# A change to a kernel

A Trainium2 kernel in raw Bass. Each change is traced through the code before it is run; then its result is given, and at the end why.

## The inputs

From the reference program:

~~~python
kernel_name = 'mk_lm_tower_d1_tok_ids512_r4_6a2ec4'
~~~

The reference program's inputs, by name, type and shape:

~~~text
x: int32 [8, 256]
L0_tok_W: float32 [128, 50257]
L0_tok_b: float32 [128]
L0_attn_Lambda_re: float32 [64]
L0_attn_Lambda_im: float32 [64]
L0_attn_B: float32 [64, 128, 2]
L0_attn_C: float32 [128, 64, 2]
L0_attn_D: float32 [128]
L0_attn_log_step: float32 [64, 1]
L0_ffn_router_w: float32 [8, 128]
L0_ffn_router_b: float32 [8]
L0_ffn_fc1_w: float32 [8, 512, 128]
L0_ffn_fc1_b: float32 [8, 512]
L0_ffn_fc2_w: float32 [8, 128, 256]
L0_ffn_fc2_b: float32 [8, 128]
~~~

## The kernel

This version passes the check below. Parts that the changes do not touch are left out, as marked.

~~~python
from contextlib import ExitStack
import numpy as np
import concourse.bass as bass
from concourse import mybir
F32 = mybir.dt.float32
BF16 = mybir.dt.bfloat16
I32 = mybir.dt.int32
U32 = mybir.dt.uint32
ALU = mybir.AluOpType
ACT = mybir.ActivationFunctionType
AX = mybir.AxisListType
P = 128
D = 128
SEQ = 256
NT = 16
GT = 4
NG = NT // GT
GW = GT * P
TOKENS = NT * P
NE = 8
# ... lines 21 to 27 stand in the diff
NTILES = TOKENS * K // P + NE - 1
SKIP = 1 << 20
EPS = 1e-5
MAGIC = 1.5 * 2.0 ** 23
# ... lines 32 to 39 left out
TWO_PI_3 = 2 * PI - TWO_PI_1 - TWO_PI_2
EXP_TAYLOR = [1 / 5040, 1 / 720, 1 / 120, 1 / 24, 1 / 6, 1 / 2, 1.0, 1.0]
# ... lines 42 to 51 stand in the diff
        def bank(name, shape=(P, 512), dt=F32):
            return ctx.enter_context(nc.psum_tensor(name, list(shape), dt))
        def sem(name):
            return ctx.enter_context(nc.semaphore(name))
        sorted_rows = nc.dram_tensor("sorted_rows", [SORTED, ROW], F32)
        results = nc.dram_tensor("results", [K * TOKENS, D], F32)
# ... lines 58 to 61 left out
        bm = sb("bm", [P, 2, D])
        cm = sb("cm", [P, 2, D])
        rw_sb = sb("rw_sb", [P, NE])
# ... lines 65 to 71 stand in the diff
        bias3 = sb("bias3", [3, NE * WE], BF16)
        ones3 = sb("ones3", [3, P], BF16)
# ... lines 74 to 83 stand in the diff
        pad = sb("pad", [P, ROW])
        col = sb("col", [P, 40])
# ... lines 86 to 114 left out
        rows = sb("rows", [P, K, NT, ROW])
        xnT = sb("xnT", [P, GW])
        top8 = sb("top8", [P, GT, 8])
        arg8 = sb("arg8", [P, GT, 8], U32)
        pick = sb("pick", [P, K, GT, NE], BF16)
        picks = sb("picks", [P, NE])
# ... lines 121 to 143 stand in the diff
        ysb = [sb(f"ysb{i}", [P, D]) for i in range(NTILES)]
        yres = sb("yres", [P, K, NT, D])
        ysum = sb("ysum", [P, GW])
        banks = [bank(f"bank{i}") for i in range(8)]
        ps_uT, ps_v, ps_vs = banks[0:3]
        ps_y = banks[3:5]
        ps_xT = banks[5:7]
# ... lines 151 to 163 stand in the diff
        s_frac = sem("s_frac"); s_trig = sem("s_trig"); s_radius = sem("s_radius"); s_decay = sem("s_decay")
        s_bbar = sem("s_bbar"); s_bbarTp = sem("s_bbarTp"); s_bbarT = sem("s_bbarT"); s_cmat = sem("s_cmat")
        s_split = sem("s_split"); s_biasp = sem("s_biasp"); s_bias = sem("s_bias")
        s_n1 = sem("s_n1"); s_un = sem("s_un"); s_uTp = sem("s_uTp"); s_uT = sem("s_uT")
# ... lines 168 to 177 stand in the diff
        s_gt = sem("s_gt"); s_gw = sem("s_gw")
        s_ys = sem("s_ys")
        s_yl = [sem(f"s_yl{g}") for g in range(NG)]; s_fin = sem("s_fin"); s_out = sem("s_out")
# ... lines 181 to 185 left out
        def _(sp):
            sp.dma_start(tok_sb[:, :], tok).then_inc(s_tok, 16)
            sp.dma_start(prm[:, :], prm_in).then_inc(s_prm, 16)
            sp.dma_start(bm[:, :, :], b_mat).then_inc(s_bc, 16)
            sp.dma_start(cm[:, :, :], c_mat).then_inc(s_bc, 16)
# ... lines 191 to 198 stand in the diff
            sp.wait_ge(s_gath[NG - 1], 16 * GT)
            for e in range(NE):
                sp.wait_ge(s_bu, e + 1)
                sp.dma_start(w_sb[:, e * WE:(e + 1) * WE], w_all[:, e * WE:(e + 1) * WE]).then_inc(s_w, 16)
                if e == 3:
                    sp.wait_ge(s_biasp, 1)
                    for k in range(3):
                        sp.dma_start(bias3[k:k + 1, :].rearrange("o (e c) -> o e c", e=NE)[:, :, 0:D],
                                     bias_p[:, k, :]).then_inc(s_bias, 16)
            def tile_row(i):
# ... lines 209 to 220 stand in the diff
            for g in range(0, NG, 2):
                sp.wait_ge(s_fin, g + 1)
                sp.dma_start(group_rows(out_rows, g * GW), res[:, GT * g:GT * g + GT, :]).then_inc(s_out, 16)
            sp.wait_ge(s_out, 16 * NG)
        @block.gpsimd
        def _(pool):
            gp = nc.gpsimd
            def gather(g):
                for j in range(GT):
                    t = GT * g + j
                    gp.indirect_dma_start(res[:, t, :], None, emb_table,
                                          bass.IndirectOffsetOnAxis(ap=tok_sb[:, t:t + 1], axis=0)
                                          ).then_inc(s_gath[g], 16)
            gp.iota(ktab[:, :], [[1, SEQ + 1]], base=0, channel_multiplier=0,
# ... lines 235 to 241 stand in the diff
            pool.wait_ge(s_tok, 16)
            gather(0)
            gather(1)
            gp.memset(ones_b[:, :], 1.0).then_inc(s_pool, 1)
            gp.iota(iota_e[:, :, :], [[0, GT], [1, NE]], base=0, channel_multiplier=0,
                    allow_small_or_imprecise_dtypes=True).then_inc(s_pool, 1)
            gp.iota(seen[:, 0, :], [[REGION // P, NE]], base=1, channel_multiplier=0,
                    allow_small_or_imprecise_dtypes=True).then_inc(s_pool, 1)
            gp.memset(one_row[:, :], 1.0).then_inc(s_pool, 1)
# ... lines 251 to 270 stand in the diff
            gp.memset(pad[:, D:D + 1].bitcast(I32), SKIP).then_inc(s_const, 1)
            gp.memset(ones3[:, :], 1.0).then_inc(s_ones3, 1)
            pool.wait_ge(s_const, 3)
            pool.wait_ge(s_b2, 16)
            gp.tensor_copy(bias_p[:, 0, :], bias_f[:, :]).then_inc(s_split, 1)
            pool.wait_ge(s_split, 1)
            gp.tensor_tensor(bias_r[:, :], bias_f[:, :], bias_p[:, 0, :], ALU.subtract).then_inc(s_split, 1)
            pool.wait_ge(s_split, 2)
            gp.tensor_copy(bias_p[:, 1, :], bias_r[:, :]).then_inc(s_split, 1)
            pool.wait_ge(s_split, 3)
# ... lines 281 to 287 stand in the diff
                for j in range(GT):
                    for k in range(K):
# ... lines 290 to 305 stand in the diff
            n = [0]
            def begin(ins):
                ins.then_inc(s_dve, 1)
                n[0] += 1
            def settle():
                dve.wait_ge(s_dve, n[0])
            def step(ins):
                begin(ins)
                settle()
# ... lines 315 to 442 left out
            def add_gelu(g):
                for h in range(2):
                    dve.wait_ge(s_gel, 2 * g + h + 1)
                    t = GT * g + 2 * h
                    e = res[:, t:t + 2, :].rearrange("p j d -> p (j d)")
                    step(v.tensor_tensor(e, e, gel[:, h * SEQ:(h + 1) * SEQ], ALU.add))
                    for j in range(2 * h, 2 * h + 2):
                        begin(v.bn_stats(stats[:, j, :], res[:, GT * g + j, :]))
                settle()
                if g >= 2:
                    dve.wait_ge(s_xn, GT * (g - 1))
                scalars(1, g, s_n2)
# ... lines 455 to 474 left out
            def find_slots(g):
                dve.wait_ge(s_pos, g + 1)
                step(v.tensor_tensor(ptmp[:, :, :, :],
                                     ps_pos[:, None, :].to_broadcast([P, K, GT * NE])
                                     .rearrange("p k (j e) -> p k j e", e=NE),
                                     pick[:, :, :, :], ALU.mult))
                with nc.allow_low_precision(reason="row numbers are exact integers"):
# ... lines 482 to 487 stand in the diff
            radius_and_inverse()
            input_matrix()
# ... lines 490 to 497 left out
            find_slots(0)
            add_gelu(1)
# ... lines 500 to 575 stand in the diff
                if g >= 1:
                    dve.wait_ge(s_fin, g)
# ... lines 578 to 582 left out
        def _(act):
# ... lines 584 to 591 left out
            def normed_u(g):
                act.wait_ge(s_n1, 2 * g + 2)
                for j in range(GT):
                    if g >= 1:
                        act.wait_ge(s_uTp, g)
                    a.activation(un[:, j, :], res[:, GT * g + j, :], ACT.Identity,
                                 bias=nmr[:, 0, g % 2, j:j + 1], scale=rstd[:, 0, g % 2, j:j + 1]
# ... lines 599 to 604 left out
            def gelu(g):
                for h in range(2):
# ... lines 607 to 609 left out
                    a.activation(gel[:, h * SEQ:(h + 1) * SEQ], ps_y[h][:, 0:SEQ], ACT.Gelu_apprx_tanh
                                 ).then_inc(s_gel, 1)
            def normed_x(g):
                act.wait_ge(s_n2, 2 * g + 2)
                for j in range(GT):
                    a.activation(rows[:, 0, GT * g + j, 0:D], res[:, GT * g + j, :], ACT.Identity,
# ... lines 616 to 621 stand in the diff
                        act.wait_ge(s_lg, g)
                    a.copy(xnT[:, h * SEQ:(h + 1) * SEQ], ps_xT[h][:, 0:SEQ]).then_inc(s_xnT, 1)
            def second_rows(g):
                act.wait_ge(s_xn, GT * g + GT)
                q = slice(GT * g, GT * g + GT)
                a.copy(rows[:, 1, q, 0:D], rows[:, 0, q, 0:D]).then_inc(s_rows, 1)
# ... lines 628 to 631 left out
            a.activation(decay[:, :].rearrange("p (b t) -> p b t", b=2),
                         ktab[:, None, 0:SEQ].to_broadcast([P, 2, SEQ]), ACT.Identity,
                         bias=col[:, 31:32], scale=0.0).then_inc(s_decay, 1)
# ... lines 635 to 639 left out
            normed_u(3); copy_uT(3)
            normed_x(1); copy_xnT(1); second_rows(1)
# ... lines 642 to 661 stand in the diff
                q = slice(CHUNKS[c], CHUNKS[c + 1])
                a.activation(gate_t[:, q], xt[:, q, D + 1], ACT.Tanh, scale=0.5).then_inc(s_gt, 1)
# ... lines 664 to 671 stand in the diff
                gate(i)
                if i in CHUNKS:
# ... lines 674 to 681 stand in the diff
                act.dma_start(yres[:, 1, GT * g:GT * g + GT, :], group_rows(results, TOKENS + g * GW)).then_inc(s_yl[g], 16)
            for g in range(1, NG, 2):
# ... lines 684 to 686 left out
        def _(pe):
            te = nc.tensor
            def turn_u(g):
                if g >= 1:
                    pe.wait_ge(s_uT, g)
                for j in range(GT):
                    pe.wait_ge(s_un, GT * g + j + 1)
                    ins = te.transpose(ps_uT[:, j * P:(j + 1) * P], un[:, j, :], ident[:, :])
# ... lines 695 to 703 left out
            def outputs(g, h):
                if g == 0:
                    pe.wait_ge(s_cmat, 3)
                else:
                    pe.wait_ge(s_gel, 2 * g)
                pe.wait_ge(s_zrot, 2 * g + 2)
                for j in range(2 * h, 2 * h + 2):
                    q = ps_y[h][:, (j % 2) * P:(j % 2 + 1) * P]
                    te.matmul(q, zrot[:, 0, j * P:(j + 1) * P], cmat[:, 0, :], start=True, stop=False)
# ... lines 713 to 718 stand in the diff
                        pe.wait_ge(s_xnT, 2 * g)
                    for j in range(2):
                        pe.wait_ge(s_xn, GT * g + 2 * h + j + 1)
                        ins = te.transpose(ps_xT[h][:, j * P:(j + 1) * P], rows[:, 0, GT * g + 2 * h + j, 0:D],
                                           ident[:, :])
                    ins.then_inc(s_xTp, 1)
            def logits(g):
                if g == 0:
                    pe.wait_ge(s_rw, 32)
                    pe.wait_ge(s_const, 1)
                else:
                    pe.wait_ge(s_slot, g)
                    pe.wait_ge(s_diff, 2 * g)
                te.matmul(ps_lg, one_row[:, :], rb_row[:, None, :].to_broadcast([1, GT, NE]), start=True, stop=False)
                for j in range(GT):
                    pe.wait_ge(s_xnT, 2 * g + j // 2 + 1)
                    ins = te.matmul(ps_lg[:, j * NE:(j + 1) * NE], xnT[:, j * P:(j + 1) * P], rw_sb[:, :],
                                    start=False, stop=(j == GT - 1))
                ins.then_inc(s_lg, 1)
            def positions(g):
                pe.wait_ge(s_pick, g + 1)
                if g >= 1:
                    pe.wait_ge(s_slot, g)
                    pe.wait_ge(s_seen, g)
                else:
                    pe.wait_ge(s_const, 1)
                te.matmul(ps_pos, ones_b[:, :],
                          seen[:, g:g + 1, :].to_broadcast([P, GT, NE]), start=True, stop=False)
                for k in range(K):
                    for j in range(GT - 1):
                        te.matmul(ps_pos[:, (j + 1) * NE:GT * NE], ones_b[:, :],
                                  pick[:, k, j:j + 1, :].to_broadcast([P, GT - 1 - j, NE]), start=False, stop=False)
                for k in range(K):
                    ins = te.matmul(ps_pos, before[:, :], pick[:, k, :, :].rearrange("p j e -> p (j e)"),
                                    start=False, stop=(k == K - 1))
                ins.then_inc(s_pos, 1)
# ... lines 755 to 771 left out
            turn_u(3)
            turn_x(1)
# ... lines 774 to 847 stand in the diff
    exponent = np.where(i % 2 == 0, i, i + 1).astype(np.float32) / np.float32(D)
    angle = (at / np.power(np.float32(10000.0), exponent)).astype(np.float32)
    table = np.where(i % 2 == 0, np.cos(angle), np.sin(angle)).astype(np.float32)
    return np.ascontiguousarray(table.reshape(P // 2, GT, D))
def constant_columns():
    top = np.repeat(np.array([1.0, 0.0], np.float32), P // 2)
    fixed = [np.float32(PI / 2)] + [np.float32(c) for c in EXP_TAYLOR[1:] + ROOT_SERIES * GT]
    return np.concatenate([top[:, None], 1 - top[:, None], np.tile(np.array(fixed, np.float32), (P, 1))], axis=1)
def kernel(**inputs):
# ... lines 857 to 859 left out
    lay = np.ascontiguousarray
    def twice(a):
# ... lines 862 to 867 stand in the diff
        "emb_b": lay(x["L0_tok_b"]),
        "pos": positions_table(),
        "prm_in": lay(np.concatenate([
            twice(x["L0_attn_Lambda_re"]), twice(x["L0_attn_Lambda_im"]), twice(x["L0_attn_log_step"]),
            x["L0_attn_D"].reshape(-1, 1), constant_columns()], axis=1)),
        "b_mat": lay(np.concatenate([b_in, b_in])),
# ... lines 874 to 884 stand in the diff
    args = [nc.dram_tensor(name, a.shape, mybir.dt.from_np(a.dtype), kind="ExternalInput").ap()
            for name, a in arrays.items()]
# ... lines 887 to 889 left out
~~~

## The check

Each version is built for the chip and then run in the instruction-level simulator with its race detector on. The run must end, and the outputs must be finite and agree with the reference within bounds. A version can fail by a data race, a semaphore race, a deadlock, NaN or inf, wrong values, a read of memory that it has not written, or a refusal by the build. The simulator fills memory that was never written with NaN and refuses most reads of bytes that still belong to an earlier tile. The race detector takes semaphore waits and drains, with what follows from them, as order. Queue order serves between TensorE's matmuls and transposes, except in the row-tile case below; on another engine it does not order a compute instruction's write after an earlier compute instruction's read, whatever the distance. It also counts as data races, when nothing orders them, two engines on one PSUM bank and 32-partition quadrant, reads included; two matmuls from different row tiles of one tiling mode into one bank and quadrant; and two Pool instructions in which different Q7 cores both read or both write the same 16 partitions, the cores being counted from each operand's start partition. A wait on an engine's compute instruction covers its earlier compute instructions. Most reads of SBUF or PSUM bytes last written under another tensor's name are refused, padding included.

## Change 1, to the kernel above

~~~diff
--- before.py
+++ after.py
@@ -21,7 +21,8 @@
 XE = NE + 1
 K = 2
 HID = 256
-WE = 2 * HID + 2 * D
+W1 = 2 * HID + 4
+WE = W1 + 2 * D
 ROW = D + 2
 REGION = TOKENS + P
 SORTED = NE * REGION
@@ -42,10 +43,21 @@
 NH = len(EXP_TAYLOR) - 1
 NPRM = 7 + NH + GT * NR
 AHEAD = 3
-CHUNKS = [0, 2, 4] + list(range(8, NTILES, 4)) + [NTILES]
+FULL = [g * GT * K - (NE - 1) for g in (2, 3)]
+SPAN = [(0, FULL[0]), (FULL[0], FULL[1]), (FULL[1], NTILES)]
+EARLY = FULL[1]
+LATE = NTILES - EARLY
+LONGEST = max(b - a for a, b in SPAN)
+CHUNKS = [0, 2, 4, FULL[0], 13, EARLY, 21, 25, 29, 33, 36, NTILES]
+MIXED = 8
 def chunk_of(i):
     return max(c for c in range(len(CHUNKS) - 1) if CHUNKS[c] <= i)
-def lm_tower(nc, tok, emb_table, emb_b, pos, prm_in, b_mat, c_mat, router_w, router_b, w_all, b1, b2, out):
+def sides(i):
+    return i % 2 if i >= MIXED else 0
+def bank_user(i):
+    earlier = [t for t in range(i) if sides(t) == sides(i)]
+    return earlier[-1] if earlier else None
+def lm_tower(nc, tok, emb_table, emb_b, pos, prm_in, b_mat, c_mat, router_w, router_b, w_all, b2, out):
     with ExitStack() as ctx:
         def sb(name, shape, dt=F32):
             return ctx.enter_context(nc.sbuf_tensor(name, shape, dt))
@@ -65,7 +77,6 @@
         rb_row = sb("rb_row", [1, NE])
         one_row = sb("one_row", [1, P])
         w_sb = sb("w_sb", [P, NE * WE])
-        b1_sb = sb("b1_sb", [XE, 2 * HID])
         bias_f = sb("bias_f", [NE, D])
         bias_r = sb("bias_r", [NE, D])
         bias_p = sb("bias_p", [NE, 3, D], BF16)
@@ -74,10 +85,11 @@
         ident = sb("ident", [P, P])
         ones_b = sb("ones_b", [P, P], BF16)
         before = sb("before", [P, P], BF16)
+        upto = sb("upto", [P, P], BF16)
         ktab = sb("ktab", [P, SEQ + 1])
         iota_e = sb("iota_e", [P, GT, NE])
         seen = sb("seen", [P, NG + 1, NE], BF16)
-        iota_t = sb("iota_t", [XE, NTILES])
+        iota_t = sb("iota_t", [XE, LONGEST])
         region_e = sb("region_e", [XE, 1])
         weight_e = sb("weight_e", [XE, 1])
         one_e = sb("one_e", [XE, 1])
@@ -121,23 +133,31 @@
         ptmp = sb("ptmp", [P, K, GT, NE])
         slot = sb("slot", [P, K, NT], I32)
         tab = sb("tab", [XE, 8])
+        ends = sb("ends", [XE, 2])
         tiles_b = sb("tiles_b", [XE, 1], BF16)
-        begun = sb("begun", [XE, NTILES])
-        owner = sb("owner", [XE, NTILES])
-        rowval = sb("rowval", [XE, NTILES])
-        rowcut = sb("rowcut", [XE, NTILES])
-        rowdup = sb("rowdup", [XE, NTILES])
+        tab_a = sb("tab_a", [NE, 8])
+        ends_a = sb("ends_a", [NE, 2])
+        tiles_a = sb("tiles_a", [NE, 1], BF16)
+        begun_a = sb("begun_a", [NE, LONGEST])
+        owner_a = sb("owner_a", [NE, LONGEST])
+        done = sb("done", [XE, 1])
+        begun = sb("begun", [XE, LATE])
+        owner = sb("owner", [XE, LATE])
+        rowval = sb("rowval", [XE, LATE])
+        rowcut = sb("rowcut", [XE, LATE])
+        rowdup = sb("rowdup", [XE, LATE])
+        row_t = sb("row_t", [1, LONGEST])
         ones_e = sb("ones_e", [XE, P])
         iota_p = sb("iota_p", [P, 1])
-        repeat = sb("repeat", [P, NTILES], I32)
-        dest = sb("dest", [P, NTILES], I32)
+        repeat = sb("repeat", [P, LATE], I32)
+        dest = sb("dest", [P, LATE], I32)
         tile_ri = sb("tile_ri", [1, NTILES], I32)
         tile_wi = sb("tile_wi", [1, NTILES], I32)
-        bias_t = sb("bias_t", [P, 4, NTILES])
+        warm = sb("warm", [1, 2])
         xt = sb("xt", [P, NTILES, ROW])
         gate_t = sb("gate_t", [P, NTILES])
         gate_w = sb("gate_w", [P, NTILES])
-        w1b = [sb(f"w1b{j}", [P, 2 * HID]) for j in range(3)]
+        w1b = [sb(f"w1b{j}", [P, W1]) for j in range(4)]
         xT = [sb(f"xT{j}", [P, P]) for j in range(2)]
         sil = [sb(f"sil{j}", [P, HID]) for j in range(2)]
         act_h = [sb(f"act_h{j}", [P, HID]) for j in range(2)]
@@ -151,13 +171,14 @@
         ps_lg = banks[7][:, 0:GT * NE]
         ps_pos = banks[7][:, GT * NE:2 * GT * NE]
         ps_bT = banks[7][:, 2 * GT * NE:2 * GT * NE + 2 * P]
-        ps_set = banks[0]
-        ps_t = banks[0:2]
-        ps_g = banks[2:4]
-        ps_l = banks[4:6]
-        ps_o = banks[6:8]
+        ps_tab = banks[0]
+        at_row, at_weight, at_dup = 8, 48, 128
+        ps_t = banks[6]
+        ps_g = banks[1:3]
+        ps_l = [banks[3], banks[5]]
+        ps_o = [banks[4], banks[7]]
         s_tok = sem("s_tok"); s_prm = sem("s_prm"); s_pos_in = sem("s_pos_in"); s_bc = sem("s_bc")
-        s_rw = sem("s_rw"); s_b2 = sem("s_b2"); s_w = sem("s_w"); s_biasz = sem("s_biasz")
+        s_rw = sem("s_rw"); s_b2 = sem("s_b2"); s_w = sem("s_w");
         s_ktab = sem("s_ktab"); s_rooth = sem("s_rooth"); s_ones3 = sem("s_ones3"); s_ident = sem("s_ident"); s_pool = sem("s_pool"); s_const = sem("s_const")
         s_dve = sem("s_dve"); s_act = sem("s_act")
         s_gath = [sem(f"s_gath{g}") for g in range(NG)]
@@ -168,10 +189,10 @@
         s_bu = sem("s_bu"); s_rotin = sem("s_rotin"); s_zrot = sem("s_zrot"); s_y = sem("s_y")
         s_gel = sem("s_gel"); s_n2 = sem("s_n2"); s_xn = sem("s_xn"); s_rows = sem("s_rows")
         s_xTp = sem("s_xTp"); s_xnT = sem("s_xnT"); s_lg = sem("s_lg"); s_pick = sem("s_pick")
-        s_seen = sem("s_seen"); s_pos = sem("s_pos"); s_diff = sem("s_diff"); s_slot = sem("s_slot"); s_scat = sem("s_scat")
+        s_seen = sem("s_seen"); s_pos = sem("s_pos"); s_diff = sem("s_diff"); s_slot = sem("s_slot"); s_scat = [sem(f"s_scat{g}") for g in range(NG)]
         s_cnt = sem("s_cnt"); s_tiles = sem("s_tiles"); s_begin = sem("s_begin"); s_owner = sem("s_owner")
-        s_tab = sem("s_tab"); s_table = sem("s_table"); s_pads = sem("s_pads")
-        s_repeat = sem("s_repeat"); s_dest = sem("s_dest"); s_biast = sem("s_biast"); s_biastc = sem("s_biastc")
+        s_tab = sem("s_tab"); s_table = sem("s_table"); s_done = sem("s_done"); s_pads = sem("s_pads")
+        s_dup = sem("s_dup"); s_repeat = sem("s_repeat"); s_dest = sem("s_dest"); s_rowt = sem("s_rowt")
         s_xt = [sem(f"s_xt{i}") for i in range(NTILES)]
         s_tp = sem("s_tp"); s_te = sem("s_te"); s_wb = sem("s_wb"); s_gate = sem("s_gate"); s_lin = sem("s_lin")
         s_sil = sem("s_sil"); s_a = sem("s_a"); s_op = sem("s_op"); s_oe = sem("s_oe")
@@ -191,8 +212,6 @@
             sp.dma_start(rw_sb[:, :], router_w).then_inc(s_rw, 16)
             sp.dma_start(rb_row[:, :], router_b).then_inc(s_rw, 16)
             sp.dma_start(bias_f[:, :], b2).then_inc(s_b2, 16)
-            sp.wait_ge(s_biasz, 1)
-            sp.dma_start(b1_sb[0:NE, :], b1).then_inc(s_w, 16)
             sp.wait_ge(s_const, 3)
             sp.dma_start(sorted_rows[:, :].rearrange("(e q) d -> q e d", e=NE)[0:P, :, :],
                          pad[:, None, :].to_broadcast([P, NE, ROW])).then_inc(s_pads, 16)
@@ -209,12 +228,17 @@
                 return sp.value_load(tile_ri[0:1, i:i + 1], min_val=0, max_val=SORTED - P)
             def load(i, r):
                 sp.dma_start(xt[:, i, :], sorted_rows[bass.ds(r, P), :]).then_inc(s_xt[i], 16)
-            sp.wait_ge(s_table, 2)
-            early = [tile_row(i) for i in range(AHEAD)]
-            sp.wait_ge(s_pads, 16)
-            sp.wait_ge(s_scat, 16 * K * NT)
-            for i in range(NTILES):
-                load(i, early[i] if i < AHEAD else tile_row(i))
+            landed = 0
+            for part, (lo, hi) in enumerate(SPAN):
+                sp.wait_ge(s_table, 2 * part + 2)
+                held = [tile_row(i) for i in range(lo, lo + AHEAD)]
+                if part == len(SPAN) - 1:
+                    sp.wait_ge(s_pads, 16)
+                for g in range(landed, part + 2):
+                    sp.wait_ge(s_scat[g], 16 * K * GT)
+                landed = part + 2
+                for i in range(lo, hi):
+                    load(i, held[i - lo] if i < lo + AHEAD else tile_row(i))
             sp.wait_ge(s_ys, 16 * NTILES)
             for g in range(NG):
                 sp.dma_start(yres[:, 0, GT * g:GT * g + GT, :], group_rows(results, g * GW)).then_inc(s_yl[g], 16)
@@ -235,7 +259,6 @@
                     allow_small_or_imprecise_dtypes=True).then_inc(s_ktab, 1)
             gp.memset(ident[:, :], 0.0).then_inc(s_pool, 1)
             gp.memset(root_h[:, :, :], 0.0).then_inc(s_rooth, 1)
-            gp.memset(b1_sb[:, :], 0.0).then_inc(s_biasz, 1)
             pool.wait_ge(s_pool, 1)
             gp.affine_select(out=ident[:, :], in_=ident[:, :], compare_op=ALU.not_equal, fill=1.0, base=0,
                              pattern=[[-1, P]], channel_multiplier=1).then_inc(s_ident, 1)
@@ -251,20 +274,24 @@
             pool.wait_ge(s_pool, 5)
             gp.affine_select(out=before[:, :], in_=ones_b[:, :], compare_op=ALU.is_gt, fill=0.0, base=0,
                              pattern=[[1, P]], channel_multiplier=-1).then_inc(s_pool, 1)
+            gp.affine_select(out=upto[:, :], in_=ones_b[:, :], compare_op=ALU.is_ge, fill=0.0, base=0,
+                             pattern=[[1, P]], channel_multiplier=-1).then_inc(s_pool, 1)
             gather(2)
             gather(3)
-            gp.iota(iota_t[:, :], [[1, NTILES]], base=0, channel_multiplier=0,
+            gp.iota(iota_t[:, :], [[1, LONGEST]], base=0, channel_multiplier=0,
                     allow_small_or_imprecise_dtypes=True).then_inc(s_pool, 1)
             gp.iota(region_e[:, :], [[0, 1]], base=P, channel_multiplier=REGION,
                     allow_small_or_imprecise_dtypes=True).then_inc(s_pool, 1)
             gp.iota(weight_e[:, :], [[0, 1]], base=0, channel_multiplier=WE,
                     allow_small_or_imprecise_dtypes=True).then_inc(s_pool, 1)
+            gp.iota(row_t[:, :], [[P, LONGEST]], base=0, channel_multiplier=0,
+                    allow_small_or_imprecise_dtypes=True).then_inc(s_rowt, 1)
             gp.memset(one_e[:, :], 1.0).then_inc(s_pool, 1)
             gp.memset(ones_e[:, :], 1.0).then_inc(s_pool, 1)
             gp.iota(iota_p[:, :], [[0, 1]], base=0, channel_multiplier=1,
                     allow_small_or_imprecise_dtypes=True).then_inc(s_pool, 1)
             gp.memset(pad[:, :], 0.0).then_inc(s_pool, 1)
-            pool.wait_ge(s_pool, 13)
+            pool.wait_ge(s_pool, 14)
             for k in range(K):
                 gp.iota(rows[:, k, :, D:D + 1].bitcast(I32).rearrange("p (g j) o -> p g (j o)", j=GT),
                         [[GW, NG], [1, GT]], base=k * TOKENS, channel_multiplier=GT).then_inc(s_const, 1)
@@ -281,7 +308,9 @@
             gp.tensor_tensor(bias_r[:, :], bias_r[:, :], bias_p[:, 1, :], ALU.subtract).then_inc(s_split, 1)
             pool.wait_ge(s_split, 4)
             gp.tensor_copy(bias_p[:, 2, :], bias_r[:, :]).then_inc(s_biasp, 1)
-            for g in range(NG):
+            bound = pool.alloc_register("last_result")
+            pool.reg_mov(bound, K * TOKENS - 1)
+            def scatter_rows(g):
                 pool.wait_ge(s_rows, g + 1)
                 pool.wait_ge(s_diff, 2 * g + 2)
                 pool.wait_ge(s_slot, g + 1)
@@ -290,16 +319,24 @@
                         t = GT * g + j
                         gp.indirect_dma_start(sorted_rows[:, :],
                                               bass.IndirectOffsetOnAxis(ap=slot[:, k, t:t + 1], axis=0),
-                                              rows[:, k, t, :], None).then_inc(s_scat, 16)
-            bound = pool.alloc_register("last_result")
-            pool.reg_mov(bound, K * TOKENS - 1)
-            for i in range(NTILES):
-                pool.wait_ge(s_dest, chunk_of(i) + 1)
+                                              rows[:, k, t, :], None).then_inc(s_scat[g], 16)
+            def scatter_result(i):
+                if i < EARLY:
+                    target = xt[:, i, D:D + 1].bitcast(I32)
+                else:
+                    pool.wait_ge(s_dest, chunk_of(i) - chunk_of(EARLY) + 1)
+                    target = dest[:, i - EARLY:i - EARLY + 1]
                 pool.wait_ge(s_oe, i + 1)
-                gp.indirect_dma_start(results[:, :],
-                                      bass.IndirectOffsetOnAxis(ap=dest[:, i:i + 1], axis=0),
+                gp.indirect_dma_start(results[:, :], bass.IndirectOffsetOnAxis(ap=target, axis=0),
                                       ysb[i][:, :], None, bounds_check=bound, oob_is_err=False
                                       ).then_inc(s_ys, 16)
+            for g in range(NG - 1):
+                scatter_rows(g)
+            scatter_result(0)
+            scatter_result(1)
+            scatter_rows(NG - 1)
+            for i in range(2, NTILES):
+                scatter_result(i)
         @block.vector
         def _(dve):
             v = nc.vector
@@ -482,6 +519,105 @@
                     v.tensor_reduce(slot[:, :, GT * g:GT * g + GT], ptmp[:, :, :, :], AX.X, ALU.add).then_inc(s_slot, 1)
                 dve.wait_ge(s_slot, g + 1)
                 dve.wait_ge(s_seen, g + 1)
+            start_a, end_a = ends_a[:, 0:1], ends_a[:, 1:2]
+            full_a, base_a, cut_a, take_a = (tab_a[:, i:i + 1] for i in range(4))
+            def early_counts(part):
+                if part == 0:
+                    begin(v.memset(done[:, :], 0.0))
+                    begin(v.tensor_scalar(weight_e[:, :], weight_e[:, :], float((NE - 1) * WE), None, ALU.min))
+                dve.wait_ge(s_cnt, part + 1)
+                step(v.tensor_scalar(full_a, ps_tab[0:NE, 0:1], region_e[0:NE, :], 1.0 / P, ALU.subtract, ALU.mult))
+                step(v.tensor_scalar(full_a, full_a, -(P - 1) / (2.0 * P), MAGIC, ALU.add, ALU.add))
+                v.scalar_tensor_tensor(tiles_a[:, :], full_a, MAGIC, done[0:NE, :],
+                                       ALU.subtract, ALU.add).then_inc(s_tiles, 1)
+                dve.wait_ge(s_tiles, part + 1)
+            def early_owners(part):
+                n_t = SPAN[part][1] - SPAN[part][0]
+                early_t = iota_t[0:NE, 0:n_t]
+                dve.wait_ge(s_begin, part + 1)
+                step(v.tensor_copy(ends_a[:, :], ps_tab[0:NE, 1:3]))
+                begin(v.tensor_scalar(begun_a[:, 0:n_t], early_t, start_a, None, ALU.is_ge))
+                begin(v.tensor_tensor(base_a, start_a, done[0:NE, :], ALU.add))
+                begin(v.tensor_scalar(cut_a, end_a, float(n_t), None, ALU.min))
+                begin(v.scalar_tensor_tensor(take_a, start_a, float(n_t), done[0:NE, :], ALU.min, ALU.add))
+                settle()
+                begin(v.scalar_tensor_tensor(owner_a[:, 0:n_t], early_t, end_a, begun_a[:, 0:n_t], ALU.is_lt, ALU.mult))
+                begin(v.scalar_tensor_tensor(base_a, base_a, -float(P), region_e[0:NE, :], ALU.mult, ALU.add))
+                settle()
+                v.tensor_tensor(done[0:NE, :], take_a, cut_a, ALU.subtract).then_inc(s_owner, 1)
+                dve.wait_ge(s_owner, part + 1)
+            def early_table(part):
+                lo, hi = SPAN[part]
+                dve.wait_ge(s_tab, part + 1)
+                v.tensor_tensor(tile_ri[:, lo:hi], ps_tab[0:1, at_row:at_row + hi - lo], row_t[:, 0:hi - lo],
+                                ALU.add).then_inc(s_table, 1)
+                v.tensor_copy(tile_wi[:, lo:hi], ps_tab[0:1, at_weight:at_weight + hi - lo]).then_inc(s_table, 1)
+            start, end = ends[:, 0:1], ends[:, 1:2]
+            last, count, tiles, rowbase, regdone = (tab[:, i:i + 1] for i in range(5))
+            late_t = iota_t[:, 0:LATE]
+            def late_counts():
+                begin(v.memset(last, float(P)))
+                begin(v.memset(count, float(NTILES * P)))
+                begin(v.scalar_tensor_tensor(regdone, done[:, :], -float(P), region_e[:, :], ALU.mult, ALU.add))
+                settle()
+                dve.wait_ge(s_cnt, 3)
+                step(v.tensor_copy(tab[0:NE, 0:1], ps_tab[0:NE, 0:1]))
+                step(v.tensor_tensor(tab[0:NE, 1:2], tab[0:NE, 0:1], region_e[0:NE, :], ALU.subtract))
+                begin(v.tensor_scalar(last, last, float(P), None, ALU.subtract))
+                step(v.tensor_scalar(tiles, count, P / 2 - 0.5, 1.0 / P, ALU.add, ALU.mult))
+                step(v.tensor_scalar(tiles, tiles, MAGIC, None, ALU.add))
+                v.scalar_tensor_tensor(tiles_b[:, :], tiles, MAGIC, done[:, :],
+                                       ALU.subtract, ALU.add).then_inc(s_tiles, 1)
+                dve.wait_ge(s_tiles, 3)
+            def late_owners():
+                dve.wait_ge(s_begin, 3)
+                step(v.tensor_copy(ends[:, :], ps_tab[0:XE, 1:3]))
+                begin(v.tensor_scalar(begun[:, :], late_t, start, None, ALU.is_ge))
+                begin(v.scalar_tensor_tensor(rowbase, start, -float(P), regdone, ALU.mult, ALU.add))
+                settle()
+                begin(v.scalar_tensor_tensor(owner[:, :], late_t, end, begun[:, :], ALU.is_lt, ALU.mult))
+                begin(v.tensor_scalar(rowval[:, :], late_t, float(P), rowbase, ALU.mult, ALU.add))
+                settle()
+                begin(v.scalar_tensor_tensor(rowcut[:, :], rowval[:, :], last, owner[:, :], ALU.min, ALU.mult))
+                v.scalar_tensor_tensor(rowdup[:, :], rowval[:, :], last, owner[:, :],
+                                       ALU.subtract, ALU.mult).then_inc(s_owner, 1)
+                settle()
+                dve.wait_ge(s_owner, 3)
+            def late_table():
+                dve.wait_ge(s_tab, 3)
+                dve.wait_ge(s_dup, 1)
+                v.tensor_copy(tile_ri[:, EARLY:NTILES], ps_tab[0:1, at_row:at_row + LATE]).then_inc(s_table, 1)
+                v.tensor_copy(tile_wi[:, EARLY:NTILES], ps_tab[0:1, at_weight:at_weight + LATE]).then_inc(s_table, 1)
+                v.tensor_scalar(repeat[:, :], ps_tab[:, at_dup:at_dup + LATE], iota_p[:, :], float(SKIP),
+                                ALU.is_gt, ALU.mult).then_inc(s_repeat, 1)
+            def expert_weights(i):
+                at = dve.value_load(tile_wi[0:1, i:i + 1], min_val=0, max_val=(NE - 1) * WE)
+                if i >= 4:
+                    dve.wait_ge(s_a, 2 * i - 6)
+                v.tensor_copy(w1b[i % 4][:, :], w_sb[:, bass.ds(at, W1)]).then_inc(s_wb, 1)
+            def gated(i):
+                for c in range(2):
+                    if c == 0:
+                        dve.wait_ge(s_wb, i + 1)
+                        dve.wait_ge(s_lin, i + 1)
+                        if i >= 2:
+                            dve.wait_ge(s_op, i - 1)
+                    dve.wait_ge(s_sil, 2 * i + c + 1)
+                    q = slice(c * P, (c + 1) * P)
+                    v.scalar_tensor_tensor(act_h[i % 2][:, q], ps_l[sides(i)][:, q],
+                                           w1b[i % 4][:, 2 * HID + 2 + c:2 * HID + 3 + c],
+                                           sil[i % 2][:, q], ALU.add, ALU.mult).then_inc(s_a, 1)
+            def weigh(i):
+                if i not in CHUNKS:
+                    return
+                c = CHUNKS.index(i)
+                dve.wait_ge(s_gt, c + 1)
+                q = slice(CHUNKS[c], CHUNKS[c + 1])
+                if q.start >= EARLY:
+                    r = slice(q.start - EARLY, q.stop - EARLY)
+                    dve.wait_ge(s_repeat, 1)
+                    v.tensor_tensor(dest[:, r], xt[:, q, D].bitcast(I32), repeat[:, r], ALU.add).then_inc(s_dest, 1)
+                v.tensor_scalar(gate_w[:, q], gate_t[:, q], 0.5, 0.5, ALU.mult, ALU.add).then_inc(s_gw, 1)
             positions_bias()
             dve.wait_ge(s_rooth, 1)
             embed(0)
@@ -500,76 +636,40 @@
             scan(2)
             choose(1)
             find_slots(1)
+            early_counts(0)
             add_gelu(2)
+            early_owners(0)
             scan(3)
+            early_table(0)
             choose(2)
-            find_slots(2)
-            add_gelu(3)
-            choose(3)
-            find_slots(3)
-            last, count, tiles, start, end, rowbase = (tab[:, i:i + 1] for i in range(6))
-            begin(v.memset(last, float(P)))
-            step(v.memset(count, float(NTILES * P)))
-            begin(v.tensor_scalar(weight_e[:, :], weight_e[:, :], float((NE - 1) * WE), None, ALU.min))
-            dve.wait_ge(s_cnt, 1)
-            step(v.tensor_copy(tab[0:NE, 0:1], ps_set[0:NE, 0:1]))
-            step(v.tensor_tensor(tab[0:NE, 1:2], tab[0:NE, 0:1], region_e[0:NE, :], ALU.subtract))
-            begin(v.tensor_scalar(last, last, float(P), None, ALU.subtract))
-            step(v.tensor_scalar(tiles, count, P / 2 - 0.5, 1.0 / P, ALU.add, ALU.mult))
-            step(v.tensor_scalar(tiles, tiles, MAGIC, None, ALU.add))
-            step(v.tensor_scalar(tiles, tiles, MAGIC, None, ALU.subtract))
-            v.tensor_copy(tiles_b[:, :], tiles).then_inc(s_tiles, 1)
-            dve.wait_ge(s_begin, 1)
-            step(v.tensor_copy(start, ps_set[0:XE, 1:2]))
-            begin(v.tensor_tensor(end, start, tiles, ALU.add))
-            step(v.tensor_scalar(begun[:, :], iota_t[:, :], start, None, ALU.is_ge))
-            begin(v.scalar_tensor_tensor(owner[:, :], iota_t[:, :], end, begun[:, :], ALU.is_lt, ALU.mult))
-            step(v.scalar_tensor_tensor(rowbase, start, -float(P), region_e[:, :], ALU.mult, ALU.add))
-            step(v.tensor_scalar(rowval[:, :], iota_t[:, :], float(P), rowbase, ALU.mult, ALU.add))
-            v.scalar_tensor_tensor(rowcut[:, :], rowval[:, :], last, owner[:, :],
-                                   ALU.min, ALU.mult).then_inc(s_owner, 1)
-            v.scalar_tensor_tensor(rowdup[:, :], rowval[:, :], last, owner[:, :],
-                                   ALU.subtract, ALU.mult).then_inc(s_owner, 1)
-            dve.wait_ge(s_tab, 1)
-            v.tensor_copy(tile_ri[:, :], ps_set[0:1, 8:8 + NTILES]).then_inc(s_table, 1)
-            v.tensor_copy(tile_wi[:, :], ps_set[0:1, 48:48 + NTILES]).then_inc(s_table, 1)
-            dve.wait_ge(s_biast, 1)
-            v.tensor_scalar(repeat[:, :], ps_set[:, 288:288 + NTILES], iota_p[:, :], float(SKIP),
-                            ALU.is_gt, ALU.mult).then_inc(s_repeat, 1)
-            v.tensor_copy(bias_t[:, :, :].rearrange("p c t -> p (c t)"),
-                          ps_set[:, 128:128 + 4 * NTILES]).then_inc(s_biastc, 1)
-            def expert_weights(i):
-                at = dve.value_load(tile_wi[0:1, i:i + 1], min_val=0, max_val=(NE - 1) * WE)
-                if i >= 3:
-                    dve.wait_ge(s_lin, i - 2)
-                v.tensor_copy(w1b[i % 3][:, :], w_sb[:, bass.ds(at, 2 * HID)]).then_inc(s_wb, 1)
-            def gated(i):
-                for c in range(2):
-                    if c == 0:
-                        dve.wait_ge(s_lin, i + 1)
-                        if i >= 2:
-                            dve.wait_ge(s_op, i - 1)
-                    dve.wait_ge(s_sil, 2 * i + c + 1)
-                    q = slice(c * P, (c + 1) * P)
-                    v.scalar_tensor_tensor(act_h[i % 2][:, q], ps_l[i % 2][:, q], bias_t[:, 2 + c, i:i + 1],
-                                           sil[i % 2][:, q], ALU.add, ALU.mult).then_inc(s_a, 1)
-            def weigh(c):
-                dve.wait_ge(s_gt, c + 1)
-                q = slice(CHUNKS[c], CHUNKS[c + 1])
-                v.tensor_tensor(dest[:, q], xt[:, q, D].bitcast(I32), repeat[:, q], ALU.add).then_inc(s_dest, 1)
-                v.tensor_scalar(gate_w[:, q], gate_t[:, q], 0.5, 0.5, ALU.mult, ALU.add).then_inc(s_gw, 1)
             dve.wait_ge(s_table, 2)
-            dve.wait_ge(s_w, 16 + 16 * NE)
+            dve.wait_ge(s_w, 16 * NE)
             expert_weights(0)
             expert_weights(1)
-            dve.wait_ge(s_repeat, 1)
-            dve.wait_ge(s_biastc, 1)
+            find_slots(2)
+            early_counts(1)
+            add_gelu(3)
             for i in range(NTILES):
                 if i + 2 < NTILES:
+                    if i + 2 == FULL[0]:
+                        dve.wait_ge(s_table, 4)
+                    if i + 2 == FULL[1]:
+                        dve.wait_ge(s_table, 6)
                     expert_weights(i + 2)
                 gated(i)
-                if i in CHUNKS:
-                    weigh(CHUNKS.index(i))
+                weigh(i)
+                if i == 0:
+                    early_owners(1)
+                if i == 1:
+                    early_table(1)
+                    choose(3)
+                if i == 2:
+                    find_slots(3)
+                    late_counts()
+                if i == 3:
+                    late_owners()
+                if i == 4:
+                    late_table()
             for g in range(NG):
                 dve.wait_ge(s_yl[g], 32)
                 q = slice(GT * g, GT * g + GT)
@@ -616,6 +716,11 @@
                                  bias=nmr[:, 1, g % 2, j:j + 1], scale=rstd[:, 1, g % 2, j:j + 1]
                                  ).then_inc(s_xn, 1)
             def copy_xnT(g):
+                if g == NG - 1:
+                    act.wait_ge(s_xTp, 2 * g + 2)
+                    act.wait_ge(s_lg, g)
+                    a.copy(xnT[:, :], ps_xT[0][:, :]).then_inc(s_xnT, 2)
+                    return
                 for h in range(2):
                     act.wait_ge(s_xTp, 2 * g + h + 1)
                     if g >= 1:
@@ -642,20 +747,22 @@
             gelu(2)
             normed_x(2); copy_xnT(2); second_rows(2)
             gelu(3)
-            normed_x(3); copy_xnT(3); second_rows(3)
+            act.wait_ge(s_rowt, 1)
+            a.activation(warm[:, :], row_t[:, 0:2], ACT.Silu)
             def turn_copy(i):
                 act.wait_ge(s_tp, i + 1)
                 if i >= 2:
                     act.wait_ge(s_lin, i - 1)
-                a.copy(xT[i % 2][:, :], ps_t[i % 2][:, 0:P]).then_inc(s_te, 1)
+                a.copy(xT[i % 2][:, :], ps_t[:, 0:P]).then_inc(s_te, 1)
             def gate(i):
                 act.wait_ge(s_gate, i + 1)
+                act.wait_ge(s_wb, i + 1)
                 if i >= 2:
                     act.wait_ge(s_a, 2 * i - 2)
                 for c in range(2):
                     q = slice(c * P, (c + 1) * P)
-                    a.activation(sil[i % 2][:, q], ps_g[i % 2][:, q], ACT.Silu, bias=bias_t[:, c, i:i + 1]
-                                 ).then_inc(s_sil, 1)
+                    a.activation(sil[i % 2][:, q], ps_g[i % 2][:, q], ACT.Silu,
+                                 bias=w1b[i % 4][:, 2 * HID + c:2 * HID + c + 1]).then_inc(s_sil, 1)
             def router_gates(c):
                 for i in range(CHUNKS[c], CHUNKS[c + 1]):
                     act.wait_ge(s_xt[i], 16)
@@ -664,8 +771,7 @@
             def keep(i):
                 act.wait_ge(s_op, i + 1)
                 act.wait_ge(s_gw, chunk_of(i) + 1)
-                a.activation(ysb[i][:, :], ps_o[i % 2][:, 0:D], ACT.Identity, scale=gate_w[:, i:i + 1]).then_inc(s_oe, 1)
-            act.wait_ge(s_biastc, 1)
+                a.activation(ysb[i][:, :], ps_o[sides(i)][:, 0:D], ACT.Identity, scale=gate_w[:, i:i + 1]).then_inc(s_oe, 1)
             turn_copy(0)
             turn_copy(1)
             for i in range(NTILES):
@@ -674,8 +780,13 @@
                     router_gates(CHUNKS.index(i))
                 if i + 2 < NTILES:
                     turn_copy(i + 2)
+                if i == 0:
+                    normed_x(3)
+                    copy_xnT(3)
                 if i >= 1:
                     keep(i - 1)
+                if i == 1:
+                    second_rows(3)
             keep(NTILES - 1)
             act.wait_ge(s_ys, 16 * NTILES)
             for g in range(NG):
@@ -713,6 +824,13 @@
                     te.matmul(q, zrot[:, 1, j * P:(j + 1) * P], cmat[:, 1, :], start=False, stop=False)
                     ins = te.matmul(q, uT[:, g % 2, j * P:(j + 1) * P], diag[:, :], start=False, stop=True)
                 ins.then_inc(s_y, 1)
+            def turn_last_x():
+                g = NG - 1
+                pe.wait_ge(s_xnT, 2 * g)
+                for j in range(GT):
+                    pe.wait_ge(s_xn, GT * g + j + 1)
+                    ins = te.transpose(ps_xT[0][:, j * P:(j + 1) * P], rows[:, 0, GT * g + j, 0:D], ident[:, :])
+                ins.then_inc(s_xTp, 2)
             def turn_x(g):
                 for h in range(2):
                     if g >= 1:
@@ -774,74 +892,116 @@
             logits(1)
             outputs(2, 0)
             positions(1)
+            def count_rows(part):
+                if part == 0:
+                    pe.wait_ge(s_uT, NG)
+                    pe.wait_ge(s_const, 1)
+                pe.wait_ge(s_seen, part + 2)
+                te.matmul(ps_tab[0:NE, 0:1], seen[:, part + 2, :], ones_b[:, 0:1], start=True, stop=True).then_inc(s_cnt, 1)
+            def find_ends(part):
+                n_e, n_tiles = (XE, tiles_b) if part == 2 else (NE, tiles_a)
+                pe.wait_ge(s_tiles, part + 1)
+                te.matmul(ps_tab[0:n_e, 1:2], before[0:n_e, 0:n_e], n_tiles[:, :], start=True, stop=True)
+                te.matmul(ps_tab[0:n_e, 2:3], upto[0:n_e, 0:n_e], n_tiles[:, :],
+                          start=True, stop=True).then_inc(s_begin, 1)
+            def list_tiles(part):
+                n_t = SPAN[part][1] - SPAN[part][0]
+                pe.wait_ge(s_owner, part + 1)
+                if part < 2:
+                    te.matmul(ps_tab[0:1, at_row:at_row + n_t], base_a, owner_a[:, 0:n_t], start=True, stop=True)
+                    te.matmul(ps_tab[0:1, at_weight:at_weight + n_t], weight_e[0:NE, :], owner_a[:, 0:n_t],
+                              start=True, stop=True).then_inc(s_tab, 1)
+                else:
+                    te.matmul(ps_tab[0:1, at_row:at_row + n_t], one_e[:, :], rowcut[:, :], start=True, stop=True)
+                    te.matmul(ps_tab[0:1, at_weight:at_weight + n_t], weight_e[:, :], owner[:, :],
+                              start=True, stop=True).then_inc(s_tab, 1)
+                    te.matmul(ps_tab[:, at_dup:at_dup + n_t], ones_e[:, :], rowdup[:, :],
+                              start=True, stop=True).then_inc(s_dup, 1)
+            base_a = tab_a[:, 1:2]
+            count_rows(0)
             outputs(2, 1)
             b_times_u(3)
+            find_ends(0)
             turn_x(2)
             logits(2)
+            list_tiles(0)
             outputs(3, 0)
             positions(2)
+            count_rows(1)
             outputs(3, 1)
-            turn_x(3)
-            logits(3)
-            positions(3)
-            pe.wait_ge(s_uT, NG)
-            pe.wait_ge(s_seen, NG)
-            te.matmul(ps_set[0:NE, 0:1], seen[:, NG, :], ones_b[:, 0:1], start=True, stop=True).then_inc(s_cnt, 1)
-            pe.wait_ge(s_tiles, 1)
-            te.matmul(ps_set[0:XE, 1:2], before[0:XE, 0:XE], tiles_b[:, :], start=True, stop=True).then_inc(s_begin, 1)
-            pe.wait_ge(s_owner, 2)
-            te.matmul(ps_set[0:1, 8:8 + NTILES], one_e[:, :], rowcut[:, :], start=True, stop=True)
-            te.matmul(ps_set[0:1, 48:48 + NTILES], weight_e[:, :], owner[:, :], start=True, stop=True).then_inc(s_tab, 1)
-            pe.wait_ge(s_w, 16 + 16 * NE)
-            pe.wait_ge(s_table, 2)
-            for c in range(4):
-                ins = te.matmul(ps_set[:, 128 + c * NTILES:128 + (c + 1) * NTILES], b1_sb[:, c * P:(c + 1) * P],
-                                owner[:, :], start=True, stop=True)
-            te.matmul(ps_set[:, 288:288 + NTILES], ones_e[:, :], rowdup[:, :], start=True, stop=True).then_inc(s_biast, 1)
-            pe.wait_ge(s_slot, NG)
-            pe.wait_ge(s_biastc, 1)
+            find_ends(1)
             def turn(i):
                 pe.wait_ge(s_xt[i], 16)
-                if i >= 2:
-                    pe.wait_ge(s_te, i - 1)
-                te.transpose(ps_t[i % 2][:, 0:P], xt[:, i, 0:D], ident[:, :]).then_inc(s_tp, 1)
+                if i == 0:
+                    pe.wait_ge(s_xnT, 2 * NG - 2)
+                else:
+                    pe.wait_ge(s_te, i)
+                te.transpose(ps_t[:, 0:P], xt[:, i, 0:D], ident[:, :]).then_inc(s_tp, 1)
             def first(i):
                 pe.wait_ge(s_wb, i + 1)
                 pe.wait_ge(s_te, i + 1)
                 if i >= 2:
                     pe.wait_ge(s_sil, 2 * i - 2)
+                if i == 0:
+                    pe.wait_ge(s_rotin, NG)
                 for c in range(2):
-                    ins = te.matmul(ps_g[i % 2][:, c * P:(c + 1) * P], w1b[i % 3][:, c * P:(c + 1) * P],
+                    ins = te.matmul(ps_g[i % 2][:, c * P:(c + 1) * P], w1b[i % 4][:, c * P:(c + 1) * P],
                                     xT[i % 2][:, :], start=True, stop=True)
                 ins.then_inc(s_gate, 1)
-                if i >= 2:
-                    pe.wait_ge(s_a, 2 * i - 2)
+                if bank_user(i) is None:
+                    pe.wait_ge(s_gel, 2 * NG - 1)
+                    if i > 0:
+                        pe.wait_ge(s_xnT, 2 * NG)
+                else:
+                    pe.wait_ge(s_a, 2 * bank_user(i) + 2)
                 for c in range(2):
-                    ins = te.matmul(ps_l[i % 2][:, c * P:(c + 1) * P], w1b[i % 3][:, (2 + c) * P:(3 + c) * P],
+                    ins = te.matmul(ps_l[sides(i)][:, c * P:(c + 1) * P], w1b[i % 4][:, (2 + c) * P:(3 + c) * P],
                                     xT[i % 2][:, :], start=True, stop=True)
                 ins.then_inc(s_lin, 1)
             def second(i):
                 at = pe.value_load(tile_wi[0:1, i:i + 1], min_val=0, max_val=(NE - 1) * WE)
-                if i >= 2:
-                    pe.wait_ge(s_oe, i - 1)
+                if bank_user(i) is None:
+                    pe.wait_ge(s_gel, 2 * NG)
+                    if i > 0:
+                        pe.wait_ge(s_slot, NG)
+                else:
+                    pe.wait_ge(s_oe, bank_user(i) + 1)
                 for c in range(2):
                     pe.wait_ge(s_a, 2 * i + c + 1)
-                    te.matmul(ps_o[i % 2][:, 0:D], act_h[i % 2][:, c * P:(c + 1) * P],
-                              w_sb[:, bass.ds(at + 2 * HID + c * D, D)], start=(c == 0), stop=False)
-                te.matmul(ps_o[i % 2][:, 0:D], ones3[:, :], bias3[:, bass.ds(at, D)],
+                    te.matmul(ps_o[sides(i)][:, 0:D], act_h[i % 2][:, c * P:(c + 1) * P],
+                              w_sb[:, bass.ds(at + W1 + c * D, D)], start=(c == 0), stop=False)
+                te.matmul(ps_o[sides(i)][:, 0:D], ones3[:, :], bias3[:, bass.ds(at, D)],
                           start=False, stop=True).then_inc(s_op, 1)
+            pe.wait_ge(s_table, 2)
+            pe.wait_ge(s_w, 16 * NE)
             pe.wait_ge(s_bias, 48)
             pe.wait_ge(s_ones3, 1)
-            pe.wait_ge(s_biastc, 1)
             turn(0)
             turn(1)
             first(0)
             for i in range(NTILES):
                 if i + 2 < NTILES:
                     turn(i + 2)
+                if i == 0:
+                    turn_last_x()
                 if i + 1 < NTILES:
                     first(i + 1)
+                if i == 0:
+                    list_tiles(1)
+                if i == FULL[0]:
+                    pe.wait_ge(s_table, 4)
+                if i == FULL[1]:
+                    pe.wait_ge(s_table, 6)
                 second(i)
+                if i == 0:
+                    logits(3)
+                if i == 1:
+                    positions(3)
+                    count_rows(2)
+                if i == 2:
+                    find_ends(2)
+                if i == 3:
+                    list_tiles(2)
 def positions_table():
     at = np.arange(1, SEQ + 1, dtype=np.float32)[:, None]
     i = np.arange(D)
@@ -862,6 +1022,9 @@
         return np.concatenate([a.reshape(-1, 1)] * 2)
     b_in = x["L0_attn_B"].transpose(0, 2, 1)
     c_in = x["L0_attn_C"].transpose(1, 2, 0)
+    fc1 = x["L0_ffn_fc1_w"].transpose(2, 0, 1)
+    fc1_bias = x["L0_ffn_fc1_b"].reshape(NE, 4, P).transpose(2, 0, 1)
+    fc2 = x["L0_ffn_fc2_w"].reshape(NE, D, 2, P).transpose(3, 0, 2, 1).reshape(P, NE, 2 * D)
     arrays = {
         "tok": lay(x["x"].reshape(NG, P, GT).transpose(1, 0, 2).reshape(P, NT)),
         "emb_table": lay(x["L0_tok_W"].T),
@@ -874,11 +1037,7 @@
         "c_mat": lay(np.concatenate([c_in, c_in[:, ::-1]])),
         "router_w": lay(x["L0_ffn_router_w"].T),
         "router_b": lay(x["L0_ffn_router_b"].reshape(1, NE)),
-        "w_all": lay(np.concatenate([
-            x["L0_ffn_fc1_w"].transpose(2, 0, 1),
-            x["L0_ffn_fc2_w"].reshape(NE, D, 2, P).transpose(3, 0, 2, 1).reshape(P, NE, 2 * D)], axis=2
-        ).reshape(P, NE * WE)),
-        "b1": lay(x["L0_ffn_fc1_b"]),
+        "w_all": lay(np.concatenate([fc1, fc1_bias, fc2], axis=2).reshape(P, NE * WE)),
         "b2": lay(x["L0_ffn_fc2_b"]),
     }
     nc = bacc.Bacc("TRN2", target_bir_lowering=False, num_devices=1)
~~~

### Trace

1. The diff in order.
- Constants: W1=516, WE=772. With K=2, TOKENS=2048 and NTILES=39: FULL=[9,17], SPAN=(0,9),(9,17),(17,39), EARLY=17, LATE=LONGEST=22. `sides` and `bank_user` are new.
- SBUF: `b1_sb` and `bias_t` go; `upto`, `ends`, `tab_a`, `ends_a`, `tiles_a`, `begun_a`, `owner_a`, `done`, `row_t`, `warm` and a fourth `w1b` come; late tables narrow to 22.
- PSUM: ps_tab bank 0, ps_g banks 1-2, ps_l 3/5, ps_o 4/7, ps_t 6.
- Semaphores: `s_scat` per group; `s_done`, `s_dup`, `s_rowt` new.
- SP loads in three parts; Pool adds `upto` and `row_t`, and interleaves scatters.
- DVE, ACT and PE run group 3's routing inside the tile loop; the host packs fc1 bias into `w_all`.

2. Pool counts. s_pool: ident 1; ones_b, iota_e, seen, one_row make 5; before, upto 7; iota_t, region_e, weight_e 10; one_e, ones_e, iota_p, pad 14. `pool.wait_ge(s_pool, 14)` agrees. `row_t` increments s_rowt, yet DVE reads it without that wait. Is that ordered? The `row_t` iota precedes the s_const instructions on Pool; PE waits `s_const, 1`, and DVE's wait on s_tab follows PE. A wait on a compute instruction covers earlier compute instructions of its engine, so the read is ordered. The same chain covers the in-place `weight_e` write, since DVE has passed `s_pos` by then.

3. Tile arithmetic. Two groups give 2048 rows; eight experts waste at most 8·127=1016, so at least ceil(1032/128)=9 full tiles exist. Three groups give 3072 rows and at least 17. Both parts are always filled. The floor: for r=0, k−127/256 rounds to k; for r=127, k+0.496 rounds to k. `done` becomes minus the tiles taken (`take_a` − `cut_a`), so `base_a` = region − P·start + P·taken, and adding P·t gives the next untouched full tile. Late: (count+63.5)/128 rounds to the ceiling; the row 8 dummy has 39 tiles, `last`=0, its weight clamped to 7·WE, and its `rowdup` exceeds every partition number, so all its results are skipped. `upto` (j−p ≥ 0) is the inclusive prefix, `before` the exclusive one. bf16 counts stay small integers.

4. Weights. fc1 columns 0-511, biases 512-515, fc2 from 516. `gate` uses 512+c, `gated` 514+c, `second` `at + W1 + c * D`; host order fc1, fc1_bias, fc2 agrees. bias3 keeps stride WE and reads `ds(at, D)`. `w1b[i % 4]` at i=4 waits s_a 2, which gated(0) supplies; gated(0) waited for s_lin 1 and s_sil, so PE and ACT are done with that buffer. At i=38: s_a 70 = tile 34's second increment.

5. Bank 0. count_rows(0) waits s_uT 4, after ACT's last uT copy. find_ends waits s_tiles, after DVE's count read; list_tiles waits s_owner, after the ends copy. Can count_rows(1) overwrite while early_table(0) reads? PE has waited s_pick 3, from choose(2), which follows early_table(0) on DVE. In part 2 positions(3) waits s_pick 4, after early_table(1). late_table waits both s_tab 3 and s_dup 1 before reading, so the third matmul does not collide with it.

6. Other banks. first(0) into bank 1 waits s_rotin 4 and s_wb 1, the latter after scan(3) on DVE; the scan's own lines are left out. Bank 3: s_gel 7. Bank 4: s_gel 8. Bank 6: turn(0) waits s_xnT 6, then each turn waits `s_te, i`. sides(8)=0 with user 7; sides(9)=1 with no user, so first(9) waits s_xnT 8 (bank 5 evacuated by copy_xnT(3)) and second(9) waits s_slot 4 (bank 7 read by find_slots(3)). Tile 10 uses user 8, tile 11 user 9. Each closes.

7. Deadlock before the loop. PE count_rows(0) needs s_seen 2, group 1's; the incrementing line is left out, but find_slots(1) waits for it before early_counts(0). find_ends(0)/early_owners(0)/list_tiles(0) alternate, with add_gelu(2) depending only on earlier outputs. DVE's `s_w` 128 needs s_bu 8, from b_times_u(3), issued before list_tiles(0). find_slots(2) needs s_pos 3, already issued by PE independently of the weights wait. No cycle.

8. Deadlock in the loop. Trip 0: PE turn(2) needs s_te 2; turn_last_x needs s_xn 16, which ACT issues after gate(0) and turn_copy(2); first(1) needs s_a 2; list_tiles(1) needs s_owner 2, after gated(0) and weigh(0). weigh(0) needs only router_gates(0), issued after gate(0). Then second(0), logits(3). Trip 1: second(1) needs s_oe 1 from keep(0); choose(3) needs s_lg 4, issued; positions(3) needs s_pick 4. Trip 2: find_slots(3), late_counts, PE find_ends(2). Trip 3: late_owners, then list_tiles(2). Trip 4: late_table. PE first needs part 2 at turn(17), trip 15. Pool waits results 0 and 1 (keep(1) on trip 2) before scatter_rows(3), which needs second_rows(3) and s_slot 4. All earlier. Middle chunks: router_gates at 9 wants xt[12], in part 1, needing s_table 4 and s_scat[2], both reached without tile 9.

9. DRAM. Do loads of part 0 race with scatters of groups 2 and 3? Full tiles hold only rows written by groups 0-1, waited at 16·8=128 per `s_scat`; later scatters write higher ranks, so bytes differ. Pads fill only the first P rows of each region, below any early tile; part 2 waits s_pads. If the detector took an indirect write as the whole tensor, the already unordered pad write against scatters would have been flagged in the passing version.

10. Result targets. Early tiles use `xt[:, i, D:D+1].bitcast(I32)`; s_oe comes from ACT after it waited s_xt[i], and xt slots are never reused. Late: chunk_of(17)=5, so s_dest starts at 1, as DVE's weigh increments from chunk 5. For i=38: 10−5+1=6, and chunks 5-10 give six.

11. Increment of two: `s_xnT, 2` and `s_xTp, 2` step 6 to 8; logits(3) waits 7 and 8, copy_xnT(3) waits 8. The Trainium skill gives one as the compute increment, an overview remark rather than a stated limit of the instruction; a small risk of refusal remains.

12. Space: w1b grows 2112 bytes and w_sb 128, while b1_sb's 2048 and bias_t's 624 go; near level. `warm` reads written `row_t` after s_rowt and nothing reads `warm`.

13. Weighing: no fault was found. The riskiest new access is the early load of sorted_rows beside later scatters, closed by `sp.wait_ge(s_scat[g], 16 * K * GT)` and the full-tile count. The forecast is a pass.

Verdict before the run: it passes the check (chance of passing: 77 in 100).

### Result

The version passed the check. It also gave the right result on a Trainium2 chip.

## Why change 1 passed

A near version failed with a data race:

~~~text
RaceCondition: Single-core race (core 0)
WRITE(w1b0) without proper synchronization with prior op READ(w1b0) which is DVE instruction #371, but this WRITE is only synchronized with DVE instructions through #369.
Prior Instruction I-1761 : DVE TensorScalarPtr wait:S[s_sil]>=17 out=[dt.float32@act_h0_set:[[256, 128], [1, 128]]] in=[dt.float32@bank3_set:[[512, 128], [1, 128]], dt.float32@w1b0_set+514:[[516, 128], [1, 1]], dt.float32@sil0_set:[[256, 128], [1, 128]]] op0=AluOpType.add reverse0=False op1=AluOpType.mult reverse1=False apply_transpose=False is_tensor_scalar_addr=False is_scalar_tensor_tensor=True is_tensor_tensor_scan=False negate_second_output=False  update:S[s_a]++1
[cut]
~~~

From that version to this one:

~~~diff
--- before.py
+++ after.py
@@ -594,6 +594,5 @@
                 at = dve.value_load(tile_wi[0:1, i:i + 1], min_val=0, max_val=(NE - 1) * WE)
                 if i >= 4:
-                    dve.wait_ge(s_lin, i - 3)
-                    dve.wait_ge(s_sil, 2 * i - 6)
+                    dve.wait_ge(s_a, 2 * i - 6)
                 v.tensor_copy(w1b[i % 4][:, :], w_sb[:, bass.ds(at, W1)]).then_inc(s_wb, 1)
             def gated(i):
~~~

The easiest place to break was the reuse of the four `w1b` buffers. With the fc1 biases packed into columns 512-515, `w1b[i % 4]` has a late reader on DVE itself: `gated` takes `w1b[i % 4][:, 2 * HID + 2 + c:2 * HID + 3 + c]` as its per-partition scalar. `expert_weights(i)` overwrites the buffer of tile i-4, so it must follow both gated instructions of that tile. The line `dve.wait_ge(s_a, 2 * i - 6)` asks for 2(i-4)+2, the second `s_a` increment of tile i-4. That instruction had waited for `s_lin` and `s_sil`, so PE's and ACT's reads are covered too.

The near version waited for `s_lin, i - 3` and `s_sil, 2 * i - 6`: PE's and ACT's reads, but not DVE's own. Its message names a write of `w1b0` against a read by a DVE TensorScalarPtr waiting `s_sil` >= 17, which is tile 8, c=0, reading column 514. The writer is then likely `expert_weights(12)`. The deciding rule, from the check's text and the message, is that DVE queue order does not order a write after an earlier read. Earlier tiles escaped through PE: before `expert_weights(i)`, `gated(i-3)` waits for `s_lin` of `first(i-3)`, which up to tile 8 waits `s_a` for both gated instructions of `bank_user(i-3)`, tile i-4; `first(9)` has no `bank_user` and so no `s_a` wait, which leaves tile 8 uncovered.

The trace in hindsight. The forecast was right. Step 4 decided it: s_a 2 at i=4 and s_a 70 at i=38 both equal the second gated increment of tile i-4, and its chain to PE and ACT holds. Step 13 ranked the `sorted_rows` loads as the riskiest access, while the near version broke at `w1b`. On recount the s_pool total of 14, FULL 9 and 17, the banks, and s_dest 6 all agree. Step 6's scan(3) and step 7's s_seen rested on left-out lines. The result settles the doubt of step 11 about increments of two and that of step 9 about early loads beside later scatters; the chip run also gave the right result.

To carry over. When a change gives a rotating buffer a new reader on the same non-TensorE engine that rewrites it, check that the rewrite follows a wait or drain that covers this last reader, such as a wait on the semaphore that it increments, with the count for the tile whose buffer is reused.
